# A change to a kernel

A Trainium2 kernel in raw Bass. Each change is traced through the code before it is run; then its result is given, and at the end why.

## The inputs

From the reference program:

~~~python
kernel_name = 'mk_seq_preln_d1_jaxref_r8_1b211a'
~~~

The reference program's inputs, by name, type and shape:

~~~text
L0_attn_out: float32 [8, 512, 128]
L0_attn_W_write: float32 [128, 128]
L0_attn_W_read: float32 [128, 128]
L0_attn_W_alpha: float32 [1, 128]
L0_attn_W_beta: float32 [1, 128]
L0_attn_A_log: float32 [1]
L0_attn_dt_bias: float32 [1]
L0_ffn_Wr: float32 [128, 8]
L0_ffn_br: float32 [8]
L0_ffn_W1: float32 [8, 128, 512]
L0_ffn_b1: float32 [8, 512]
L0_ffn_W2: float32 [8, 512, 128]
L0_ffn_b2: float32 [8, 128]
~~~

## The kernel

This version passes the check below. Parts that the changes do not touch are left out, as marked.

~~~python
from contextlib import ExitStack
import concourse.bass as bass
from concourse import mybir
P = 128
TILES = 4
LEVELS = 7
LN_EPS = 1e-5
TOP_P = 0.8
X_SCALE = 16.0
FAR = 1e30
RSQRT_SEED = float(0x5F3759DF)
ALU = mybir.AluOpType
# ... lines 13 to 19 left out
def preln_layer(nc, x_in, W_write, W_read, W_alpha, W_beta, A_log, dt_bias, Wr, br, W1, b1, W2, b2, out):
    B, T, D = x_in.shape
    E, _, F = W1.shape
    N = T // P
    H = B // TILES
    G = N * B
    FB = F // P
# ... lines 27 to 31 left out
    with ctx:
# ... lines 33 to 36 left out
        x_all = sb("x_all", [P, N, B, D])
# ... lines 38 to 41 left out
        w2p = sb("w2p", [P, 2, E, FB, D], F16)
# ... lines 43 to 60 left out
        after = sb("after", [P, P])
# ... lines 62 to 66 left out
        stats = sb("stats", [P, G, 6])
        mv = sb("mv", [P, G, 2])
        sc = {k: sb("sc_" + k, [P, G]) for k in
# ... lines 70 to 95 left out
        hp = [w1f[:, E // 2 * i:E // 2 * (i + 1), :].rearrange("p e f -> p (e f)").bitcast(F16).rearrange(
# ... lines 97 to 109 left out
        gates = [sb(f"gates{h}", [P, TILES, E]) for h in range(H)]
        gT = [sb(f"gT{h}", [E, TILES, P]) for h in range(H)]
        bank = [ctx.enter_context(nc.psum_tensor(f"bank{i}", [P, 512], F32)) for i in range(8)]
        tl = lambda b: bank[b][:, :].rearrange("p (t c) -> p t c", t=TILES)
# ... lines 114 to 116 left out
        ATT_FIRST = ((0, 1, 2), (4, 5, 6))
        PREP, UP, DOWN = 3, (4, 5), (6, 7)
# ... lines 119 to 122 left out
        PART = ((0, B), (B, G))
        x_landed = [sem(f"x_landed{n}") for n in range(N)]
# ... lines 125 to 131 left out
        stats_done = sem("stats_done")
        rk_made, rkT_ps, rkT_sb, z_ps = (sem(s) for s in ("rk_made", "rkT_ps", "rkT_sb", "z_ps"))
        exp_in, exp_out = sem("exp_in"), sem("exp_out")
        ld_ready, cum_ps, cols_ready = sem("ld_ready"), sem("cum_ps"), sem("cols_ready")
        base_ready = sem("base_ready")
        scale_ready, wmax_part, small_scaled = sem("scale_ready"), sem("wmax_part"), sem("small_scaled")
# ... lines 138 to 141 left out
        w1_hi, w1_lo, w2_hi, w2_lo = sem("w1_hi"), sem("w1_lo"), sem("w2_hi"), sem("w2_lo")
        m = {k: sem("moe_" + k) for k in
             ("link", "xn", "xnT_ps", "xhi", "xlo", "lg_ps", "lg", "e", "gate", "gT_ps", "gT", "b2_ps", "acc0",
              "up_ps", "hf", "hhi", "hlo", "dn_ps", "acc", "stored")}
        block = ctx.enter_context(nc.Block())
        def done(n, h, per=1, k=0):
            return n * (H * per) + (h * per + k + 1)
        def nth(n, per=1, k=0):
            return n * per + (k + 1)
        col = lambda t, n, h, i: t[:, bass.ds(n * B + (TILES * h + i), 1)]
        cols = lambda t, n, h: t[:, bass.ds(n * B + TILES * h, TILES)]
        bc = lambda a, w: a.unsqueeze(2).to_broadcast([P, TILES, w])
# ... lines 154 to 159 stand in the diff
        def _(sp):
            sp.dma_start(x_all[:, 0, :, :], x_v[0]).then_inc(x_landed[0], 16)
            for dst, src in ((wab[:, 0:1], W_alpha.rearrange("h d -> d h")), (wab[:, 1:2], W_beta.rearrange("h d -> d h")),
                             (alog[:, :], row(A_log).to_broadcast([P, 1])), (dtb[:, :], row(dt_bias).to_broadcast([P, 1])),
                             (wrf[:, :], Wr), (br_bc[:, :], row(br).to_broadcast([P, E]))):
                sp.dma_start(dst, src).then_inc(small_landed, 16)
            for n in range(1, N):
                sp.dma_start(x_all[:, n, :, :], x_v[n]).then_inc(x_landed[n], 16)
# ... lines 168 to 170 left out
            with sp.Fori(0, N) as n:
                for h in range(H):
                    sp.wait_ge(m["acc"], 2 + done(n, h, E, E - 1))
                    sp.dma_start(out_v[:, bass.ds(n, 1), TILES * h:TILES * h + TILES, :].rearrange("p a b d -> p (a b) d"),
                                 xg(n, h)).then_inc(m["stored"], 16)
            sp.wait_ge(m["stored"], 16 * N * H)
        @block.gpsimd
        def _(pool):
# ... lines 179 to 184 left out
            pool.affine_select(out=ident[:, :], in_=ident[:, :], compare_op=ALU.not_equal, fill=1.0, base=0,
# ... lines 186 to 224 left out
            def log_decays(n, h):
                for q in range(3):
                    ins = pool.tensor_tensor(ldU[h][:, q, :, :], upto[:, :].unsqueeze(1).to_broadcast([P, TILES, P]),
                                             bc(ldp[:, q, bass.ds(n * B + TILES * h, TILES)], P), ALU.mult)
                ins.then_inc(att[h]["ldU"], 1)
            def keys(n, h):
                a = att[h]
                pool.wait_ge(a["x1"], nth(n))
                pool.tensor_copy(wkx[h][:, :, :],
                                 rkT_all[:, TILES * h:TILES * h + TILES, bass.ds(n * P, P + 1)]).then_inc(a["wkx"], 1)
                log_decays(n, h)
            def first_level(n, h):
                a = att[h]
                pool.wait_ge(a["expB"], nth(n))
                pool.tensor_tensor(rkd[h][:, :, :], wkx[h][:, :, 1:P + 1], expB[h][:, :, :],
                                   ALU.mult).then_inc(a["rkd"], 1)
                pool.wait_ge(a["LT"], nth(n))
                pool.tensor_tensor(Tn[h][:, :, :], LT[h][:, :, :],
                                   join[:, 0, :].unsqueeze(1).to_broadcast([P, TILES, P]), ALU.mult).then_inc(a["tmp0"], 1)
                pool.wait_ge(a["tmp0"], nth(n))
                pool.tensor_tensor(XT[h][:, :, :], Tn[h][:, :, :],
                                   ident[:, :].unsqueeze(1).to_broadcast([P, TILES, P]), ALU.add).then_inc(a["XT0"], 1)
            pool.wait_ge(ld_ready, 3)
            log_decays(0, 1)
            for h in range(H):
# ... lines 250 to 264 stand in the diff
                     (b1r[:, :], b1.rearrange("e (c p) -> (e c) p", p=P))]
            assert len(small) == NSMALL - 6
            for dst, src in small:
# ... lines 268 to 274 left out
            act.activation(b1s[:, :, :].rearrange("p e c -> p (e c)"), bank[7][:, 0:E * FB], ACT.Copy).then_inc(b1T_sb, 1)
            def keep_rkT(n, h):
                act.wait_ge(rkT_ps, done(n, h))
                src = tl(TURN[h] if n == 0 else TURN[0])
                if n == 0:
# ... lines 280 to 291 stand in the diff
                act.activation(s2["u"][:, :, lo:hi], s2["n"][:, :, lo:hi], ACT.Exp).then_inc(act_link, 1)
                act.activation(sc["num"][:, lo:hi], sc["mb"][:, lo:hi], ACT.Exp).then_inc(exp_out, 1)
                act.wait_ge(act_link, 2 + p)
                act.activation(sc["la"][:, lo:hi], s2["u"][:, 0, lo:hi], ACT.Ln, bias=1.0).then_inc(exp_out, 1)
            def decays_exp(p):
                lo, hi = PART[p]
                act.wait_ge(cum_ps, 3 * p + 3)
                for k, name in enumerate(("dexp", "ced", "tail")):
                    act.activation(sc[name][:, lo:hi], sums(p, k, lo, hi), ACT.Exp).then_inc(exp_out, 1)
            for h in range(H):
                keep_rkT(0, h)
            gates_exp(0)
            decays_exp(0)
            act.wait_ge(cols_ready, 1)
            def scaled(dst, bk, name, n, h):
                for i in range(TILES):
                    ins = act.activation(dst[h][:, i, :], tl(bk)[:, i, :], ACT.Copy, scale=col(sc[name], n, h, i))
# ... lines 309 to 312 left out
            def att_expB(n, h, bk):
                act.wait_ge(att[h]["B_ps"], nth(n))
                act.activation(expB[h][:, :, :], tl(bk[0]), ACT.Exp).then_inc(att[h]["expB"], 1)
            def att_dec(n, h, bk):
                act.wait_ge(att[h]["D_ps"], nth(n))
                act.activation(dec[h][:, :, :], tl(bk[0]), ACT.Exp).then_inc(att[h]["dec"], 1)
# ... lines 319 to 321 left out
            def att_x0(n, h, bk):
                act.wait_ge(att[h]["X0_ps"], nth(n))
                act.activation(X[h][:, :, :], tl(bk[2]), ACT.Copy).then_inc(att[h]["X0"], 1)
            def att_xt(n, h, bk, k):
                act.wait_ge(att[h]["turn_ps"], nth(n, LEVELS - 2, k - 1))
                act.activation(XT[h][:, :, :], tl(bk[2]), ACT.Copy).then_inc(att[h]["XT"], 1)
            def att_vnew(n, h, bk):
                act.wait_ge(att[h]["VN_ps"], nth(n))
                scaled(vnew, bk[0], "beta", n, h).then_inc(att[h]["vnew"], 1)
# ... lines 331 to 340 stand in the diff
                    att_keys(n, h, bk)
                if u == 1:
                    att_expB(n, h, bk)
                if u == 3:
                    att_dec(n, h, bk)
                if u == 4:
                    att_v(n, h, bk)
                if u == 7:
# ... lines 349 to 354 stand in the diff
                    att_oT(n, h, bk)
            def prep_at(u, n, h):
                if u == 5:
                    act.wait_ge(m["xnT_ps"], done(n, h))
                    act.activation(xp[h][:, 0, :, :], tl(PREP), ACT.Copy, scale=X_SCALE).then_inc(m["xhi"], 1)
                if u == 10:
                    act.wait_ge(m["lg"], done(n, h))
                    act.activation(pe_[:, :, :], lg[:, :, :], ACT.Exp).then_inc(m["e"], 1)
                if u == 22:
# ... lines 364 to 370 stand in the diff
                    act.wait_ge(m["up_ps"], done(n, h, UNITS, u))
                    act.wait_ge(m["hlo"], done(n, h, UNITS, u))
                    act.activation(hf[u % 2], bank[UP[u % 2]][:, :], ACT.Relu, bias=b1s[:, e, c:c + 1]).then_inc(m["hf"], 1)
                    if c == 0:
                        act.wait_ge(m["dn_ps"], done(n, h, E, e))
                    act.activation(hp[e % 2][:, 0, c, :], bank[UP[u % 2]][:, :], ACT.Relu,
# ... lines 377 to 432 stand in the diff
            def link(ins):
                count[0] += 1
                ins.then_inc(dve_link, 1)
                dve.wait_ge(dve_link, count[0])
            def rsqrt(x, y, q, link):
                link(dve.tensor_scalar(y.bitcast(I32), x.bitcast(I32), -0.5, RSQRT_SEED, ALU.mult, ALU.add))
                for _ in range(3):
# ... lines 440 to 450 stand in the diff
                link(last)
            def norms(p):
                lo, hi = PART[p]
                mean, var = mv[:, lo:hi, 0], mv[:, lo:hi, 1]
                dve.tensor_scalar(s2["v"][:, 0, lo:hi], var, LN_EPS, None, ALU.add)
# ... lines 456 to 458 left out
                link(dve.scalar_tensor_tensor(sc["f"][:, lo:hi], rstd, 1e12, rn, ALU.mult, ALU.min))
                dve.tensor_scalar(sc["one"][:, lo:hi], rstd, 1.0, None, ALU.add)
                dve.scalar_tensor_tensor(sc["nmr"][:, lo:hi], mean, -1.0, rstd, ALU.mult, ALU.mult)
            def read_keys(n, h):
                if n > 0 or h > 0:
                    dve.wait_ge(rkT_ps, done(n - 1, h) if n else h)
                for i in range(TILES):
                    g = n * B + TILES * h + i
                    ins = dve.tensor_scalar(rk[h][:, i, :], x_all[:, n, TILES * h + i, :], mv[:, g, 0:1],
                                            sc["f"][:, g:g + 1], ALU.subtract, ALU.mult)
                ins.then_inc(rk_made, 1)
            def lengths(p):
                lo, hi = PART[p]
                s = sc["nrm"][:, lo:hi]
                link(dve.tensor_tensor(s, s2["v"][:, 1, lo:hi], s2["r"][:, 1, lo:hi], ALU.mult))
                link(dve.tensor_tensor(s, s, s2["r"][:, 0, lo:hi], ALU.mult))
                link(dve.tensor_scalar(s, s, 1e-12, None, ALU.max))
            def gates_in(p):
                lo, hi = PART[p]
                z, na = s2["z"][:, :, lo:hi], s2["n"][:, :, lo:hi]
                dve.wait_ge(z_ps, PART[p][1] // TILES)
                link(dve.tensor_tensor(z, zc(p, lo, hi), sc["nrm"][:, lo:hi].unsqueeze(1).to_broadcast([P, 2, hi - lo]), ALU.mult))
                dve.wait_ge(small_landed, 16 * NSMALL)
                link(dve.tensor_scalar(s2["z"][:, 0, lo:hi], s2["z"][:, 0, lo:hi], dtb[:, :], None, ALU.add))
                dve.scalar_tensor_tensor(na, z, -1.0, z, ALU.mult, ALU.min).then_inc(exp_in, 1)
                dve.tensor_scalar(sc["mb"][:, lo:hi], s2["z"][:, 1, lo:hi], 0.0, None, ALU.min).then_inc(exp_in, 1)
            def gates_out(p):
# ... lines 486 to 492 left out
                dve.tensor_scalar(s["ld"], s["la"], nega[:, :], None, ALU.mult).then_inc(ld_ready, 1)
                dve.tensor_scalar(ldp[:, 0, lo:hi], s["la"], nega[:, :], None, ALU.mult).then_inc(ld_ready, 1)
                dve.wait_ge(ld_ready, 3 * p + 2)
# ... lines 496 to 498 left out
                dve.nop().then_inc(ld_ready, 1)
# ... lines 500 to 502 left out
            def decays_out(p):
                lo, hi = PART[p]
                dve.wait_ge(exp_out, 5 * p + 5)
                dve.tensor_scalar(sc["ndexp"][:, lo:hi], sc["dexp"][:, lo:hi], -1.0, None, ALU.mult).then_inc(cols_ready, 1)
            W1_PIECES = E // 2
            def weight_max(i):
                e = 2 * (i % W1_PIECES)
                if i == 0:
                    dve.wait_ge(w1_landed, 16)
                if i == W1_PIECES:
                    dve.wait_ge(w2_landed, 16 * E)
                t = w1f[:, e:e + 2, :].rearrange("p e f -> p (e f)") if i < W1_PIECES else w2words[:, e * F:(e + 2) * F]
                dve.tensor_reduce(wmaxes[:, i:i + 1], t, AX_X, ALU.max, apply_absolute_value=True).then_inc(wmax_part, 1)
# ... lines 516 to 522 left out
            def weight_scales():
                dve.wait_ge(scale_ready, 2)
                link(dve.scalar_tensor_tensor(wmax[:, 4:5], wmax[:, 4:5], float(P), wmax[:, 7:8], ALU.mult, ALU.add))
                link(dve.tensor_scalar(wmax[:, 4:7], wmax[:, 4:7], 1e-30, None, ALU.max))
                link(dve.tensor_scalar(wmax[:, 4:7].bitcast(I32), wmax[:, 4:7].bitcast(I32), 0x7F800000, None, ALU.bitwise_and))
                link(dve.reciprocal(wmax[:, 4:7], wmax[:, 4:7]))
                link(dve.tensor_scalar(wmax[:, 4:5], wmax[:, 4:5], 2.0 ** 14 / X_SCALE, None, ALU.mult))
                link(dve.tensor_scalar(wmax[:, 5:7], wmax[:, 5:7], 2.0 ** 12, None, ALU.mult))
                dve.nop().then_inc(scale_ready, 1)
            def weight_small():
                b1c = b1s[:, :, :].rearrange("p e c -> p (e c)")
                dve.tensor_scalar(wmax[:, 0:1], wmax[:, 6:7], X_SCALE, None, ALU.mult)
                link(dve.scalar_tensor_tensor(wmax[:, 1:2], wmax[:, 4:5], X_SCALE, wmax[:, 5:6], ALU.mult, ALU.mult))
                link(dve.reciprocal(wmax[:, 0:2], wmax[:, 0:2]))
                dve.tensor_scalar(b1c, b1c, wmax[:, 4:5], X_SCALE, ALU.mult, ALU.mult).then_inc(small_scaled, 1)
                link(dve.tensor_scalar(wrp[:, 0, :], wrf[:, :], wmax[:, 6:7], None, ALU.mult))
                dve.scalar_tensor_tensor(wrp[:, 1, :], wrf[:, :], wmax[:, 6:7], wrp[:, 0, :], ALU.mult,
                                         ALU.subtract).then_inc(small_scaled, 1)
            def att_products(n, h, bk):
# ... lines 542 to 552 left out
            def att_r(n, h, bk):
                a = att[h]
                dve.wait_ge(a["WS_ps"], nth(n))
                dve.wait_ge(a["V"], nth(n))
                for i in range(TILES):
                    ins = dve.scalar_tensor_tensor(R[h][:, i, :], tl(bk[1])[:, i, :], col(sc["ndexp"], n, h, i),
                                                   V[h][:, i, :], ALU.mult, ALU.add)
                ins.then_inc(a["R"], 1)
            def att_tn(n, h, bk, k):
                a = att[h]
                dve.wait_ge(a["T_ps"], nth(n, LEVELS - 1, k - 1))
                dve.tensor_tensor(Tn[h][:, :, :], tl(bk[0]), join[:, k, :].unsqueeze(1).to_broadcast([P, TILES, P]),
                                  ALU.mult).then_inc(a["Tn"], 1)
            def att_x(n, h, bk, k):
                a = att[h]
                if k < LEVELS - 1:
                    dve.wait_ge(a["XC_ps"], nth(n, LEVELS - 2, k - 1))
                    dve.tensor_tensor(X[h][:, :, :], tl(bk[1]), X[h][:, :, :], ALU.add).then_inc(a["X"], 1)
                else:
                    dve.wait_ge(a["last_ps"], nth(n))
                    dve.tensor_tensor(XT[h][:, :, :], tl(bk[1]), XT[h][:, :, :], ALU.add).then_inc(a["A"], 1)
            def att_s(n, h, bk):
                a = att[h]
                dve.wait_ge(a["SN_ps"], nth(n))
                dve.wait_ge(a["OT_ps"], nth(n))
                for i in range(TILES):
                    ins = dve.scalar_tensor_tensor(S[h][:, i, :], S[h][:, i, :], col(sc["ced"], n, h, i),
                                                   tl(bk[1])[:, i, :], ALU.mult, ALU.add)
# ... lines 581 to 586 stand in the diff
                dve.scalar_tensor_tensor(w1p[:, 1, e, :], w1f[:, e, :], wmax[:, 4:5], w1p[:, 0, e, :], ALU.mult,
                                         ALU.subtract).then_inc(w1_lo, 1)
            def att_at(u, n, h):
                bk = ATT
                if u == 4:
                    att_products(n, h, bk)
                if u == 6:
                    att_r(n, h, bk)
                if u in T_AT:
                    att_tn(n, h, bk, T_AT.index(u) + 1)
                if u - 1 in T_AT:
                    att_x(n, h, bk, T_AT.index(u - 1) + 1)
                if u == 22:
                    att_s(n, h, bk)
                if u == 23:
                    att_x1(n, h, bk)
# ... lines 603 to 608 left out
            def prep_at(u, n, h):
# ... lines 610 to 648 left out
                if u == 6:
                    dve.wait_ge(m["xhi"], done(n, h))
                    dve.scalar_tensor_tensor(xp[h][:, 1, :, :], tl(PREP), X_SCALE, xp[h][:, 0, :, :], ALU.mult,
                                             ALU.subtract).then_inc(m["xlo"], 1)
                if u == 8:
                    dve.wait_ge(m["lg_ps"], done(n, h))
# ... lines 655 to 662 left out
                if u == 11:
                    dve.wait_ge(m["e"], done(n, h))
# ... lines 665 to 683 left out
                if u == 17:
                    prior()
                    mlink(dve.tensor_reduce(cumt[:, :, :], cmp1[:, :, :, :], AX_X, ALU.add))
# ... lines 687 to 696 left out
                if u == 21:
                    dve.wait_ge(m["gate"], done(n, h))
                    mlink(dve.tensor_scalar(gates[h][:, :, :], gate[h][:, :, :], wmax[:, 1:2], None, ALU.mult))
                if u == 26:
                    prior()
                    dve.wait_ge(m["b2_ps"], done(n, h))
                    dve.tensor_tensor(xg(n, h), tl(PREP), xg(n, h), ALU.add).then_inc(m["acc0"], 1)
# ... lines 704 to 722 stand in the diff
                        att_at(u, *attn)
                    dve.wait_ge(m["hf"], done(n, h, UNITS, u))
# ... lines 725 to 745 stand in the diff
                ins = dve.tensor_tensor(ldU[0][:, q, :, :], upto[:, :].unsqueeze(1).to_broadcast([P, TILES, P]),
# ... lines 747 to 785 stand in the diff
                between(k, 0)
# ... lines 787 to 819 stand in the diff
                pe.wait_ge(rk_made, done(n, h))
                if n > 0:
                    pe.wait_ge(rkT_sb, n * H + h)
                for i in range(TILES):
                    ins = pe.transpose(tl(TURN[h] if n == 0 else TURN[0])[:, i, :], rk[h][:, i, :], ident[:, :])
                ins.then_inc(rkT_ps, 1)
            def alpha_beta(n, h):
                pe.wait_ge(rkT_sb, done(n, h))
                for i in range(TILES):
                    g = n * B + TILES * h + i
                    ins = pe.matmul(bank[ZC[min(n, 1)]][:, 2 * g:2 * g + 2],
                                    rkT_all[:, TILES * h + i, n * P + 1:n * P + P + 1], wab[:, :], start=True, stop=True)
                ins.then_inc(z_ps, 1)
            def decay_sums(p):
                lo, hi = PART[p]
                pe.wait_ge(ld_ready, 3 * p + 1)
                for k, t in enumerate((upto, ones, after)):
                    pe.matmul(sums(p, k, lo, hi), t[:, :], sc["ld"][:, lo:hi], start=True, stop=True).then_inc(cum_ps, 1)
# ... lines 838 to 841 left out
            pe.transpose(bank[7][:, 0:E * FB], b1r[:, :], ident[0:E * FB, 0:E * FB]).then_inc(b1T_ps, 1)
            for h in range(H):
                turn_rk(0, h)
            for h in range(H):
                alpha_beta(0, h)
# ... lines 847 to 921 left out
            def att_vn(n, h, bk):
                a = att[h]
                pe.wait_ge(a["A"], nth(n))
                for i in range(TILES):
                    ins = pe.matmul(tl(bk[0])[:, i, :], XT[h][:, i, :], R[h][:, i, :], start=True, stop=True)
                ins.then_inc(a["VN_ps"], 1)
            def att_so(n, h, bk):
# ... lines 929 to 938 left out
            def att_o(n, h, bk):
# ... lines 940 to 944 left out
            def att_at(u, n, h):
                bk = ATT
                for at, stage in ((0, att_keys), (1, att_b), (2, att_gq), (3, att_d), (4, att_v), (5, att_ws), (7, att_x0),
                                  (20, att_vn), (21, att_so), (23, att_o)):
                    if u == at:
                        stage(n, h, bk)
                if u in T_AT:
                    att_t(n, h, bk, T_AT.index(u) + 1)
                if u in TURN_AT:
                    att_turn(n, h, bk, TURN_AT.index(u) + 1)
                if u - 1 in T_AT:
                    att_xc(n, h, bk, T_AT.index(u - 1) + 1)
            def prep_at(u, n, h):
                if u == 5:
                    pe.wait_ge(m["xn"], done(n, h))
                    for i in range(TILES):
                        ins = pe.transpose(tl(PREP)[:, i, :], xn[h][:, i, :], ident[:, :])
                    ins.then_inc(m["xnT_ps"], 1)
                if u == 7:
                    pe.wait_ge(m["xlo"], done(n, h))
# ... lines 965 to 970 left out
                if u == 22:
                    pe.wait_ge(m["gate"], done(n, h))
                    for i in range(TILES):
                        ins = pe.transpose(bank[PREP][0:E, i * P:(i + 1) * P], gate[h][:, i, :], ident[:, :])
                    ins.then_inc(m["gT_ps"], 1)
                if u == 24:
                    pe.wait_ge(m["gT"], done(n, h))
# ... lines 978 to 984 stand in the diff
                    pe.wait_ge(m["hhi"], done(n, h, UNITS, u))
                    for j, (a, w) in enumerate(((0, 0), (1, 0), (0, 1))):
# ... lines 987 to 1014 stand in the diff
            decay_sums(0)
            pe.wait_ge(consts, 1)
            pe.wait_ge(cols_ready, 1)
            for stage in (att_b, att_d, att_v, att_ws, att_x0):
# ... lines 1019 to 1042 stand in the diff
                    if k > 1:
                        att_turn(0, h, ATT_FIRST[h], k - 1)
                between(k, 0)
                for h in range(H):
# ... lines 1047 to 1074 stand in the diff
    import numpy as _np
    import concourse.bacc as _bacc
    from concourse import mybir as _mybir
    from concourse.bass_utils import run_bass_kernel_spmd as _run
# ... lines 1079 to 1089 left out
~~~

## The check

Each version is built for the chip and then run in the instruction-level simulator with its race detector on. The run must end, and the outputs must be finite and agree with the reference within bounds. A version can fail by a data race, a semaphore race, a deadlock, NaN or inf, wrong values, a read of memory that it has not written, or a refusal by the build. The simulator fills memory that was never written with NaN and refuses most reads of bytes that still belong to an earlier tile.

## Change 1, to the kernel above

~~~diff
--- before.py
+++ after.py
@@ -154,6 +154,9 @@
         xg = lambda n, h: x_all[:, bass.ds(n, 1), TILES * h:TILES * h + TILES, :].rearrange("p a b d -> p (a b) d")
         NSMALL = 10
         UNITS = E * FB
+        DOWN_LAG, GATHER_LAG = FB + 1, 2 * FB + 1
+        FIRST_ROUTER = ((7, 8), (9, 10, 11), (12, 13, 14), (15, 16, 17, 18), (19, 20, 21, 22), (23, 24, 25, 26))
+        LATER = {6: (0,), 7: (1,), 8: (2, 3), **{s + 5: (s,) for s in range(4, 27)}}
         T_AT = [6 + 2 * k for k in range(1, LEVELS)]
         TURN_AT = [t + 2 for t in T_AT[:-1]]
         @block.sync
@@ -250,15 +253,21 @@
                 first_level(0, h)
             pool.wait_ge(scale_ready, 1)
             pool.partition_all_reduce(wmax[:, 4:8], wmax[:, 0:4], P, RMAX).then_inc(scale_ready, 1)
+            KEYS_AFTER = 1
             for e in range(E):
                 pool.wait_ge(w2_hi, 2 * e + 2)
                 pool.tensor_tensor(w2p[:, 1, e, :, :], w2f[:, e, :, :], w2p[:, 0, e, :, :], ALU.subtract).then_inc(w2_lo, 1)
-            pool.wait_ge(rkT_sb, N * H)
-            pool.wait_ge(ld_ready, 6)
-            with pool.Fori(0, N - 1) as n:
-                for h in range(H):
-                    keys(n + 1, h)
-                    first_level(n + 1, h)
+                if e == KEYS_AFTER:
+                    pool.wait_ge(rkT_sb, N * H)
+                    pool.wait_ge(ld_ready, 6)
+                    keys(1, 0)
+            first_level(1, 0)
+            with pool.Fori(0, N - 2) as n:
+                for group in ((n + 1, 1), (n + 2, 0)):
+                    keys(*group)
+                    first_level(*group)
+            keys(N - 1, 1)
+            first_level(N - 1, 1)
         @block.scalar
         def _(act):
             small = [(wwf[:, :], W_write), (wof[:, :], W_read), (b2_sb[:, :], b2),
@@ -280,12 +289,9 @@
                     act.activation(wkx[h][:, :, 1:P + 1], src, ACT.Copy).then_inc(att[h]["wkx"], 1)
                 act.activation(rkT_all[:, TILES * h:TILES * h + TILES, n * P + 1:n * P + P + 1], src,
                                ACT.Copy).then_inc(rkT_sb, 1)
-            def base(n):
-                act.wait_ge(rk_made, done(n, H - 1))
-                for b in range(B):
-                    g = n * B + b
-                    act.activation(x_all[:, n, b, :], x_all[:, n, b, :], ACT.Identity, scale=sc["one"][:, g:g + 1],
-                                   bias=sc["nmr"][:, g:g + 1]).then_inc(base_ready, 1)
+            def base(n, h, i):
+                act.activation(xg(n, h)[:, i, :], xg(n, h)[:, i, :], ACT.Identity, scale=col(sc["one"], n, h, i),
+                               bias=col(sc["nmr"], n, h, i)).then_inc(base_ready, 1)
             def gates_exp(p):
                 lo, hi = PART[p]
                 act.wait_ge(exp_in, 2 * p + 2)
@@ -331,10 +337,12 @@
             def att_oT(n, h, bk):
                 act.wait_ge(att[h]["OT_ps"], nth(n))
                 act.activation(oT[h][:, :, :], tl(bk[2]), ACT.Copy).then_inc(att[h]["oT"], 1)
-            def split_high(e):
+            def high_1(e):
                 act.activation(w1p[:, 0, e, :], w1f[:, e, :], ACT.Copy, scale=wmax[:, 4:5]).then_inc(w1_hi, 1)
+            def high_2(e):
                 act.activation(w2p[:, 0, e, :, :], w2f[:, e, :, :], ACT.Copy, scale=wmax[:, 5:6]).then_inc(w2_hi, 1)
                 act.activation(w2f[:, e, :, :], w2f[:, e, :, :], ACT.Copy, scale=wmax[:, 5:6]).then_inc(w2_hi, 1)
+            BASE_AT = (9, 11, 13, 15)
             def att_at(u, n, h):
                 bk = ATT
                 if u == 0:
@@ -349,6 +357,8 @@
                     att_x0(n, h, bk)
                 if u in TURN_AT:
                     att_xt(n, h, bk, TURN_AT.index(u) + 1)
+                if u in BASE_AT:
+                    base(n, h, BASE_AT.index(u))
                 if u == 20:
                     att_vnew(n, h, bk)
                 if u == 21:
@@ -364,7 +374,7 @@
                     act.wait_ge(m["gT_ps"], done(n, h))
                     act.activation(gT[h][:, :, :], bank[PREP][0:E, :].rearrange("p (t c) -> p t c", t=TILES),
                                    ACT.Copy).then_inc(m["gT"], 1)
-            def slot(moe, prep, attn):
+            def slot(moe, prep, attn, before):
                 n, h = moe
                 for u in range(UNITS):
                     e, c = divmod(u, FB)
@@ -377,56 +387,64 @@
                                    bias=b1s[:, e, c:c + 1]).then_inc(m["hhi"], 1)
                     if attn:
                         att_at(u, *attn)
+                    if before is None:
+                        for stage in FIRST_ROUTER[u] if u < len(FIRST_ROUTER) else ():
+                            prep_at(stage, *moe)
                     if prep:
-                        prep_at(u, *prep)
+                        for stage in (u,) if before else LATER.get(u, ()):
+                            prep_at(stage, *prep)
             for stage in (att_keys, att_expB, att_dec, att_v, att_x0):
                 for h in range(H):
                     stage(0, h, ATT_FIRST[h])
-            base(0)
+            act.wait_ge(rk_made, H)
+            for h in range(H):
+                for i in range(TILES):
+                    base(0, h, i)
+            keep_rkT(1, 0)
             for k in range(1, LEVELS - 1):
                 for h in range(H):
                     att_xt(0, h, ATT_FIRST[h], k)
+                if k == 1:
+                    keep_rkT(1, 1)
+                    keep_rkT(2, 0)
                 if k == 2:
-                    keep_rkT(1, 0)
+                    keep_rkT(2, 1)
+                    keep_rkT(3, 0)
                 if k == 3:
-                    keep_rkT(1, 1)
+                    keep_rkT(3, 1)
                     act.wait_ge(scale_ready, 3)
                 if k == 4:
-                    keep_rkT(2, 0)
-                    split_high(0)
-                    keep_rkT(2, 1)
-                    split_high(1)
+                    high_1(0)
+                    gates_exp(1)
+                    high_1(1)
+                    high_1(2)
                 if k == 5:
-                    keep_rkT(3, 0)
-                    split_high(2)
-                    keep_rkT(3, 1)
-                    split_high(3)
+                    for e in range(3, 6):
+                        high_1(e)
+                    decays_exp(1)
             for h in range(H):
                 att_vnew(0, h, ATT_FIRST[h])
-            split_high(4)
-            for h in range(H):
+                if h == 0:
+                    high_1(6)
+                    high_1(7)
                 att_oT(0, h, ATT_FIRST[h])
-            split_high(5)
-            for u in range(UNITS):
-                if u == 5:
-                    split_high(6)
-                    split_high(7)
+            for e in range(4):
+                high_2(e)
+            for u in range(6):
                 prep_at(u, 0, 0)
-                if u == 5:
-                    gates_exp(1)
-                if u == 10:
-                    decays_exp(1)
-            for n in range(1, N):
-                base(n)
-            act.wait_ge(cols_ready, 2)
+            for e in range(4, E):
+                high_2(e)
             act.nop().then_inc(m["hhi"], 2)
             act.wait_ge(w1_lo, E)
-            act.wait_ge(w2_lo, E)
-            with act.Fori(0, N - 1) as n:
-                slot((n, 0), (n, 1), (n + 1, 0))
-                slot((n, 1), (n + 1, 0), (n + 1, 1))
-            slot((N - 1, 0), (N - 1, 1), None)
-            slot((N - 1, 1), None, None)
+            act.wait_ge(w2_lo, 2)
+            act.wait_ge(cols_ready, 2)
+            slot((0, 0), (0, 1), (1, 0), None)
+            with act.Fori(0, N - 2) as n:
+                slot((n, 1), (n + 1, 0), (n + 1, 1), (n, 0))
+                slot((n + 1, 0), (n + 1, 1), (n + 2, 0), (n, 1))
+            slot((N - 2, 1), (N - 1, 0), (N - 1, 1), (N - 2, 0))
+            slot((N - 1, 0), (N - 1, 1), None, (N - 2, 1))
+            slot((N - 1, 1), None, None, (N - 1, 0))
         @block.vector
         def _(dve):
             count = [0]
@@ -440,11 +458,11 @@
                     link(dve.scalar_tensor_tensor(q, y, -0.5, y, ALU.mult, ALU.mult))
                     link(dve.tensor_tensor(q, q, x, ALU.mult))
                     link(dve.scalar_tensor_tensor(y, q, 1.5, y, ALU.add, ALU.mult))
-            def statistics(p):
-                for n in range(PART[p][0] // B, PART[p][1] // B):
-                    dve.wait_ge(x_landed[n], 16)
-                    for b in range(B):
-                        dve.bn_stats(stats[:, n * B + b, :], x_all[:, n, b, :]).then_inc(stats_done, 1)
+            def statistics(n):
+                dve.wait_ge(x_landed[n], 16)
+                for b in range(B):
+                    dve.bn_stats(stats[:, n * B + b, :], x_all[:, n, b, :]).then_inc(stats_done, 1)
+            def moments(p):
                 dve.wait_ge(stats_done, PART[p][1])
                 for g in range(*PART[p]):
                     last = dve.bn_aggr(mv[:, g, :], stats[:, g, :])
@@ -581,6 +599,7 @@
                 ins.then_inc(a["S"], 1)
             def att_x1(n, h, bk):
                 dve.wait_ge(att[h]["O_ps"], nth(n))
+                dve.wait_ge(base_ready, done(n, h, TILES, TILES - 1))
                 dve.tensor_tensor(xg(n, h), tl(bk[0]), xg(n, h), ALU.add).then_inc(att[h]["x1"], 1)
             def split_low(e):
                 dve.wait_ge(w1_hi, e + 1)
@@ -704,19 +723,20 @@
                     assert cnt[0] <= LINKS
                     if cnt[0] < LINKS:
                         dve.nop().then_inc(m["link"], LINKS - cnt[0])
-            def slot(moe, prep, attn):
+            def gather(group, e, i):
+                n, h = group
+                if i == 0:
+                    dve.wait_ge(m["dn_ps"], 2 + done(n, h, E, e))
+                    if e == 0:
+                        dve.wait_ge(m["acc0"], done(n, h))
+                    else:
+                        dve.wait_ge(m["acc"], 2 + done(n, h, E, e - 1))
+                ins = dve.scalar_tensor_tensor(xg(n, h)[:, i, :], tl(DOWN[e % 2])[:, i, :], gates[h][:, i, e:e + 1],
+                                               xg(n, h)[:, i, :], ALU.mult, ALU.add)
+                if i == TILES - 1:
+                    ins.then_inc(m["acc"], 1)
+            def slot(moe, prep, attn, before):
                 n, h = moe
-                def gather(e, i):
-                    if i == 0:
-                        dve.wait_ge(m["dn_ps"], 2 + done(n, h, E, e))
-                        if e == 0:
-                            dve.wait_ge(m["acc0"], done(n, h))
-                        else:
-                            dve.wait_ge(m["acc"], 2 + done(n, h, E, e - 1))
-                    ins = dve.scalar_tensor_tensor(xg(n, h)[:, i, :], tl(DOWN[e % 2])[:, i, :], gates[h][:, i, e:e + 1],
-                                                   xg(n, h)[:, i, :], ALU.mult, ALU.add)
-                    if i == TILES - 1:
-                        ins.then_inc(m["acc"], 1)
                 for u in range(UNITS):
                     e, c = divmod(u, FB)
                     if attn:
@@ -725,21 +745,27 @@
                     dve.wait_ge(m["hhi"], 2 + done(n, h, UNITS, u))
                     dve.tensor_tensor(hp[e % 2][:, 1, c, :], hf[u % 2], hp[e % 2][:, 0, c, :],
                                       ALU.subtract).then_inc(m["hlo"], 1)
-                    if e >= 2:
-                        gather(e - 2, c)
+                    if u >= GATHER_LAG:
+                        gather(moe, *divmod(u - GATHER_LAG, TILES))
+                    elif before:
+                        gather(before, *divmod(UNITS + u - GATHER_LAG, TILES))
+                    if before is None:
+                        for stage in FIRST_ROUTER[u] if u < len(FIRST_ROUTER) else ():
+                            prep_at(stage, *moe)
                     if prep:
-                        prep_at(u, *prep)
-                for e in (E - 2, E - 1):
-                    for i in range(TILES):
-                        gather(e, i)
+                        for stage in (u,) if before else LATER.get(u, ()):
+                            prep_at(stage, *prep)
             for h in range(H):
                 dve.nop().then_inc(att[h]["x1"], 1)
             statistics(0)
+            moments(0)
             norms(0)
             for h in range(H):
                 read_keys(0, h)
             lengths(0)
+            statistics(1)
             gates_in(0)
+            statistics(2)
             gates_out(0)
             dve.wait_ge(tri_ready, 1)
             for q in range(3):
@@ -747,39 +773,43 @@
                                         bc(ldp[:, q, 0:TILES], P), ALU.mult)
             ins.then_inc(att[0]["ldU"], 1)
             decays_out(0)
-            statistics(1)
+            statistics(3)
+            moments(1)
             norms(1)
+            weight_max(0)
             dve.wait_ge(zero_done, 1 + H + H)
             for h in range(H):
                 dve.nop().then_inc(att[h]["S"], 1)
             def between(k, part):
-                if k <= 2:
-                    weight_max(4 * k - 4 + 2 * part)
-                    weight_max(4 * k - 3 + 2 * part)
-                if k == 3:
+                if k <= 3:
+                    read_keys(k, part)
+                    weight_max(2 * k + part)
+                if k == 4:
                     if part == 0:
                         weight_bounds()
-                    read_keys(1, part)
-                if k == 4 and part == 0:
-                    weight_scales()
-                if k == 4 and part == 1:
-                    weight_small()
-                    read_keys(2, 0)
+                        lengths(1)
+                    else:
+                        weight_scales()
                 if k == 5:
                     if part == 0:
-                        read_keys(2, 1)
+                        gates_in(1)
+                        weight_small()
                         split_low(0)
                     else:
-                        read_keys(3, 0)
                         split_low(1)
-                if k == 6 and part == 0:
-                    read_keys(3, 1)
-                    split_low(2)
-                if k == 6 and part == 1:
-                    split_low(3)
-            for stage in (att_products, att_r):
-                for h in range(H):
-                    stage(0, h, ATT_FIRST[h])
+                        split_low(2)
+                if k == 6:
+                    if part == 0:
+                        gates_out(1)
+                        split_low(3)
+                    else:
+                        split_low(4)
+                        split_low(5)
+            for h in range(H):
+                att_products(0, h, ATT_FIRST[h])
+            for h in range(H):
+                att_r(0, h, ATT_FIRST[h])
+            weight_max(1)
             for k in range(1, LEVELS):
                 for h in range(H):
                     att_tn(0, h, ATT_FIRST[h], k)
@@ -787,33 +817,28 @@
                 for h in range(H):
                     att_x(0, h, ATT_FIRST[h], k)
                 between(k, 1)
-            for h in range(H):
-                att_s(0, h, ATT_FIRST[h])
-            lengths(1)
-            split_low(4)
-            dve.wait_ge(base_ready, B)
-            for h in range(H):
-                att_x1(0, h, ATT_FIRST[h])
-            for u in range(UNITS):
-                if u == 5:
-                    gates_in(1)
-                    split_low(5)
-                if u == 7:
-                    split_low(6)
-                    split_low(7)
-                if u == 10:
-                    gates_out(1)
-                if u == 12:
-                    decays_out(1)
+            att_s(0, 0, ATT_FIRST[0])
+            decays_out(1)
+            att_x1(0, 0, ATT_FIRST[0])
+            split_low(6)
+            for u in range(4):
                 prep_at(u, 0, 0)
-            dve.wait_ge(base_ready, G)
+            att_s(0, 1, ATT_FIRST[1])
+            prep_at(4, 0, 0)
+            att_x1(0, 1, ATT_FIRST[1])
+            split_low(7)
+            prep_at(6, 0, 0)
             dve.nop().then_inc(m["hlo"], 2)
             dve.nop().then_inc(m["acc"], 2)
-            with dve.Fori(0, N - 1) as n:
-                slot((n, 0), (n, 1), (n + 1, 0))
-                slot((n, 1), (n + 1, 0), (n + 1, 1))
-            slot((N - 1, 0), (N - 1, 1), None)
-            slot((N - 1, 1), None, None)
+            slot((0, 0), (0, 1), (1, 0), None)
+            with dve.Fori(0, N - 2) as n:
+                slot((n, 1), (n + 1, 0), (n + 1, 1), (n, 0))
+                slot((n + 1, 0), (n + 1, 1), (n + 2, 0), (n, 1))
+            slot((N - 2, 1), (N - 1, 0), (N - 1, 1), (N - 2, 0))
+            slot((N - 1, 0), (N - 1, 1), None, (N - 2, 1))
+            slot((N - 1, 1), None, None, (N - 1, 0))
+            for q in range(UNITS - GATHER_LAG, UNITS):
+                gather((N - 1, 1), *divmod(q, TILES))
         @block.tensor
         def _(pe):
             def turn_rk(n, h):
@@ -978,7 +1003,19 @@
                     for i in range(TILES):
                         ins = pe.matmul(tl(PREP)[:, i, :], gT[h][:, i, :], b2_sb[:, :], start=True, stop=True)
                     ins.then_inc(m["b2_ps"], 1)
-            def slot(moe, prep, attn):
+            def down(group, e, i):
+                n, h = group
+                if i == 0:
+                    pe.wait_ge(m["hlo"], 2 + done(n, h, UNITS, e * FB + FB - 1))
+                    pe.wait_ge(m["acc"], done(n, h, E, e))
+                for c in range(FB):
+                    for j, (a, w) in enumerate(((0, 0), (0, 1), (1, 0))):
+                        ins = pe.matmul(tl(DOWN[e % 2])[:, i, :], hp[e % 2][:, a, c, i * P:(i + 1) * P],
+                                        w2p[:, w, e, c, :], start=(c == 0 and j == 0),
+                                        stop=(c == FB - 1 and j == 2))
+                if i == TILES - 1:
+                    ins.then_inc(m["dn_ps"], 1)
+            def slot(moe, prep, attn, before):
                 n, h = moe
                 def up(u):
                     e, c = divmod(u, FB)
@@ -987,28 +1024,23 @@
                         ins = pe.matmul(bank[UP[u % 2]][:, :], w1p[:, w, e, c * P:(c + 1) * P],
                                         xp[h][:, a, :, :].rearrange("p t c -> p (t c)"), start=(j == 0), stop=(j == 2))
                     ins.then_inc(m["up_ps"], 1)
-                def down(e, i):
-                    if i == 0:
-                        pe.wait_ge(m["hlo"], 2 + done(n, h, UNITS, e * FB + FB - 1))
-                        pe.wait_ge(m["acc"], done(n, h, E, e))
-                    for c in range(FB):
-                        for j, (a, w) in enumerate(((0, 0), (0, 1), (1, 0))):
-                            ins = pe.matmul(tl(DOWN[e % 2])[:, i, :], hp[e % 2][:, a, c, i * P:(i + 1) * P],
-                                            w2p[:, w, e, c, :], start=(c == 0 and j == 0),
-                                            stop=(c == FB - 1 and j == 2))
-                    if i == TILES - 1:
-                        ins.then_inc(m["dn_ps"], 1)
                 for u in range(UNITS):
                     e, c = divmod(u, FB)
                     up(u)
                     if attn:
                         att_at(u, *attn)
+                    if before is None:
+                        for stage in FIRST_ROUTER[u] if u < len(FIRST_ROUTER) else ():
+                            prep_at(stage, *moe)
                     if prep:
-                        prep_at(u, *prep)
-                    if e >= 1:
-                        down(e - 1, c)
-                for i in range(TILES):
-                    down(E - 1, i)
+                        for stage in (u,) if before else LATER.get(u, ()):
+                            prep_at(stage, *prep)
+                    if before is None and u == DOWN_LAG:
+                        pe.wait_ge(w2_lo, E)
+                    if u >= DOWN_LAG:
+                        down(moe, *divmod(u - DOWN_LAG, TILES))
+                    elif before:
+                        down(before, *divmod(UNITS + u - DOWN_LAG, TILES))
             for stage in (att_keys, att_gq):
                 for h in range(H):
                     stage(0, h, ATT_FIRST[h])
@@ -1019,24 +1051,27 @@
                 for h in range(H):
                     stage(0, h, ATT_FIRST[h])
             def between(k, part):
-                if (k, part) == (3, 1):
+                if (k, part) == (1, 1):
                     turn_rk(1, 0)
-                if (k, part) == (4, 0):
+                if (k, part) == (2, 0):
                     alpha_beta(1, 0)
                     turn_rk(1, 1)
-                if (k, part) == (4, 1):
+                if (k, part) == (2, 1):
                     alpha_beta(1, 1)
-                if (k, part) == (5, 0):
                     turn_rk(2, 0)
-                if (k, part) == (5, 1):
+                if (k, part) == (3, 0):
                     alpha_beta(2, 0)
                     turn_rk(2, 1)
-                if (k, part) == (6, 0):
+                if (k, part) == (3, 1):
                     alpha_beta(2, 1)
                     turn_rk(3, 0)
-                if (k, part) == (6, 1):
+                if (k, part) == (4, 0):
                     alpha_beta(3, 0)
                     turn_rk(3, 1)
+                if (k, part) == (4, 1):
+                    alpha_beta(3, 1)
+                if (k, part) == (6, 1):
+                    decay_sums(1)
             for k in range(1, LEVELS):
                 for h in range(H):
                     att_t(0, h, ATT_FIRST[h], k)
@@ -1047,28 +1082,24 @@
                     att_xc(0, h, ATT_FIRST[h], k)
                 between(k, 1)
             for h in range(H):
-                att_vn(0, h, ATT_FIRST[h])
-            alpha_beta(3, 1)
-            for stage in (att_so, att_o):
-                for h in range(H):
+                for stage in (att_vn, att_so, att_o):
                     stage(0, h, ATT_FIRST[h])
-            for u in range(UNITS):
-                if u == 5:
-                    pe.wait_ge(small_scaled, 2)
-                if u == 8:
-                    decay_sums(1)
-                prep_at(u, 0, 0)
+            pe.wait_ge(small_scaled, 2)
+            prep_at(5, 0, 0)
             for h in range(H):
                 pe.wait_ge(att[h]["x1"], 1 + nth(0))
             pe.wait_ge(w1_lo, E)
-            pe.wait_ge(w2_lo, E)
             pe.wait_ge(cols_ready, 2)
             pe.nop().then_inc(m["dn_ps"], 2)
-            with pe.Fori(0, N - 1) as n:
-                slot((n, 0), (n, 1), (n + 1, 0))
-                slot((n, 1), (n + 1, 0), (n + 1, 1))
-            slot((N - 1, 0), (N - 1, 1), None)
-            slot((N - 1, 1), None, None)
+            slot((0, 0), (0, 1), (1, 0), None)
+            with pe.Fori(0, N - 2) as n:
+                slot((n, 1), (n + 1, 0), (n + 1, 1), (n, 0))
+                slot((n + 1, 0), (n + 1, 1), (n + 2, 0), (n, 1))
+            slot((N - 2, 1), (N - 1, 0), (N - 1, 1), (N - 2, 0))
+            slot((N - 1, 0), (N - 1, 1), None, (N - 2, 1))
+            slot((N - 1, 1), None, None, (N - 1, 0))
+            for q in range(UNITS - DOWN_LAG, UNITS):
+                down((N - 1, 1), *divmod(q, TILES))
 _INS = ['L0_attn_out', 'L0_attn_W_write', 'L0_attn_W_read', 'L0_attn_W_alpha', 'L0_attn_W_beta', 'L0_attn_A_log',
         'L0_attn_dt_bias', 'L0_ffn_Wr', 'L0_ffn_br', 'L0_ffn_W1', 'L0_ffn_b1', 'L0_ffn_W2', 'L0_ffn_b2']
 def kernel(**inputs):
~~~

### Trace

1. Hunks in order.
 - Constants: `DOWN_LAG`, `GATHER_LAG`, `FIRST_ROUTER`, `LATER`.
 - Pool: `keys(1, 0)` moves into the w2 loop, and the loop is re-paired as `(n+1,1),(n+2,0)`.
 - Act: `base` becomes per tile, inside the slots at u=9,11,13,15. `split_high` is split into `high_1`/`high_2`. The prologue is reordered, and the pre-loop wait becomes `w2_lo, 2`.
 - DVE: `statistics`/`moments` split, `att_x1` waits `base_ready`, `gather` runs across slots, `between` is reordered, tail added.
 - PE: `down` runs across slots, `between` is earlier, `wait_ge(w2_lo, E)` moves to u==DOWN_LAG, tail added.
 - Act, DVE and PE peel slot (0,0).

2. Sizes. `gather(e - 2, c)` in the old code used c as a tile index, so FB=TILES=4. `range(1, N)` with keys up to `(3,1)` gives N=4. B=8 and H=2. With `W1_PIECES = E // 2` and pieces 0..7, E=8, UNITS=32. So DOWN_LAG=5, GATHER_LAG=9. LATER's last key is 26+5=31, inside the slot.

3. Do all router stages run once? For (0,0), FIRST_ROUTER gives 7..26. The prologue gives act 0..5, PE 5, DVE 0..4 and 6. DVE stage 5 is not called; the DVE lines before `if u == 6` are left out, so whether stage 5 has work is unseen. PE and act act at stage 5 on `xn`, so a producer by stage 4 is what the printed text suggests. LATER covers 0..26 for (0,1), starting at u=6, after stage 26 of (0,0) at u=5; the shared link counter keeps group order.

4. Key prologue, act against PE and DVE.
 - `keep_rkT(1, 0)` needs rkT_ps 3. PE's `turn_rk(1, 0)` at (1,1) needs rk_made 3, which DVE's `read_keys(1,0)` at (1,0) gives. DVE there needs only T_ps k=1, and PE's `att_xc` k=1 does not need act's XT. It closes.
 - Act k=1 waits turn 1, issued by PE in k=2 before (2,0). `keep_rkT(1,1)` is fed at (2,0), `keep_rkT(2,0)` at (2,1), where PE's `att_xc` k=2 needs XT 1, already copied.
 - Act k=2 and k=3 repeat this; `keep_rkT(3,1)` is fed at (4,0) from `read_keys(3,1)` at (3,1). No cycle.
 - The TURN[0] bank is protected by `pe.wait_ge(rkT_sb, n * H + h)`.

5. Does act hang on `scale_ready, 3` or `gates_exp(1)`? Weight pieces: 0 and 1 before the loop, then 2k and 2k+1 for k=1..3, so all eight exist at `weight_bounds` in (4,0). `weight_scales` at (4,1) follows `att_x` k=4, which needs XT 3, copied before the wait. `gates_exp(1)` waits on `gates_in(1)` at (5,0), where z_ps must be 8; `alpha_beta(3,1)` at (4,1) follows `keep_rkT(3,1)`. DVE reaches (5,0) through T_ps k=5 only. `split_low(0)` needs w1_hi 1, from `high_1(0)` before the gates.

6. `decays_exp(1)` in act k=5 needs cum_ps 6 from PE (6,1), hence ld_ready 4 from `gates_out(1)` at (6,0), hence exp_out 7 from `gates_exp(1)`. PE's `att_xc` k=6 needs XT 5, copied first in act k=5. DVE's `split_low(3..5)` need `high_1(3..5)`, which precede the decays. `decays_out(1)` needs exp_out 10, after `att_s(0,0)`, and `att_s` needs vnew from act after the decays. Acyclic.

7. PSUM bank 3. Could `prep_at(5,0,0)` overwrite sums or rkT still being read? The definitions of `TURN`, `ZC` and `sums` are left out. PE waits `xn`, DVE makes it after `decays_out(1)`, which waits for every act exponential. So those readers have finished whatever the bank. Banks 4..6 used by ATT_FIRST[1] are released by the x1 waits; bank 7 is released by `cols_ready, 2`.

8. `base` in place. `base(0,h,i)` needs read_keys of trip 0: `act.wait_ge(rk_made, H)`. Later trips: act observed rkT_ps for (3,1), PE issued that after rk_made 8, and `norms(1)` precedes those on DVE. Counts: 8 for trip 0; group (1,0) ends at 12, and `done(1,0,4,3)` is 1·8+0+4=12; (3,1) gives 32. Act does them by u=15, DVE adds at u=23. Scale and bias are [P,1] pointers through `col`, as `scaled` already uses.

9. Down and gather counts. PE `down(e,0)` at u=4e+5 waits hlo of unit 4e+3 and acc e+1, where 2 are prefilled, so gather e-2, finished by DVE at u=4e+4. Act at u=4e waits dn_ps e+1, i.e. down e-2, whose last tile q=4e-5 is issued by PE at u=4e after `att_at` and `prep_at`. Can PE block there on act's same unit? u=20: `att_vn` waits A, from DVE u=19. u=12 and 16: turns and T need DVE's X of u-1. u=24: gT comes from act u=22. u=12 in the first slot: stage 7 needs xlo from DVE u=11. None waits on act's current unit.

10. Slot boundary: act u=0 needs down 6 of the previous group, q=27, issued at PE u=0 after `att_keys`, whose wkx comes from Pool after an older x1. DVE gathers 23..31 at u=0..8, PE downs 27..31 at u=0..4. Gather (6,0) at u=1 needs dn_ps from PE u=0. Since E is even, the DOWN parity continues. Tails: PE 27..31, DVE 23..31; down 7 needs gather 5 ending at q=23, DVE's first tail item. The store waits on acc, still issued in group order.

11. Reuse of `gates[0]`: the next writer is stage 21 of (n+1,0) in slot (n,1); the old group's gathers end at u=8, and DVE waits on `acc` past them at u=13. `xp[0]` is rewritten at u=5 after slot (n,0)'s ups, ordered by act's up_ps waits.

12. w2. Pool takes `w2_hi` 2e+2, act raises two per e. At e=1 Pool stops for x1[0]=2, rkT_sb 8, ld_ready 6, none of which depends on later `high_2` calls. `first_level(1,0)` follows all w2_lo, so PE's wait at u=5 is met. Pool loop: (1,1),(2,0),(2,1),(3,0), then (3,1): complete.

13. `act.wait_ge(w2_lo, 2)`: does `hf` overlay w2f? The lines are left out. Two hf tiles of 512 fp32 would equal two experts of w2f, matching the 2. The old DVE router ran without any w2_lo wait, so no router scratch visibly depends on it. w1f, seen overlaid by `hp`, is guarded by `act.wait_ge(w1_lo, E)`.

14. The first slot overlaps router (0,0) with attention (1,0), both h=0, which steady trips never do; a hidden overlay between them would matter, but none is printed. FIRST_ROUTER order holds: e from act u=1, gT_ps and gT at u=4, b2_ps at u=5, gather at u=9.

15. Forecast: no fault closes on the printed lines. The riskiest new access is the in-place `base` inside the slots, closed by `dve.wait_ge(base_ready, done(n, h, TILES, TILES - 1))`. The remaining doubt is overlays and DVE stage 5 in left-out lines. A pass is expected.

Verdict before the run: it passes the check (chance of passing: 76 in 100).

### Result

The version read memory that it had not written, or went out of bounds.

~~~text
RuntimeError: Attempt to read data for sbuf tensor xp0 (id: 96) accessed memory that's uninitialized
~~~

## Trying a fix

The message names `xp0`, which is `xp[0]`, read before it was written. Its slice 0 comes from act stage 5 and its slice 1 from DVE stage 6, which then raises `xlo`. The matmuls of `up` in slot (0,0) read both slices, the second one with a=1, behind only the prefilled `hhi`. PE used to run stage 7, which waits `xlo`, before any slot. The change cut its prologue to `prep_at(5, 0, 0)`, and FIRST_ROUTER puts stage 7 after `up(0)`. The remaining PE waits do not help: DVE calls `split_low(7)`, which makes `w1_lo` 8, and `att_x1(0, 1)` before `prep_at(6, 0, 0)`. PE has to wait for `xlo` 1 before the first slot. That also covers slice 0, since stage 6 waits `xhi`. Later groups run stage 7 a slot ahead of their first `up`.

~~~diff
--- before.py
+++ after.py
@@ -1087,4 +1087,5 @@
             pe.wait_ge(small_scaled, 2)
             prep_at(5, 0, 0)
+            pe.wait_ge(m["xlo"], done(0, 0))
             for h in range(H):
                 pe.wait_ge(att[h]["x1"], 1 + nth(0))
~~~

With the wait, both slices of `xp[0]` are written before `up(0)`. It adds no cycle: DVE stage 6 needs act's `xhi`, act needs `xnT_ps` from PE stage 5, already issued, and DVE's earlier waits need nothing from PE's slots. The next `xlo` increment follows `hf` of unit 11, so it is ordered after this wait. What remains is a second fault behind this one, likely an overlay in left-out lines or a prologue ordering. Chance of passing: 82 in 100.

The patched version passed the check.

The run confirms that the `xlo` wait ahead of the first slot removes the uninitialised read; the patched version was not run on a chip. The wait cures the fault and adds no order beyond what `up(0)` needs: PE gives up only starting that matmul group before DVE stage 6 ends. The second fault that the forecast kept as its remaining risk, an overlay in left-out lines or a prologue ordering, did not show. The printed code shows no second place to mend.

## Why change 1 failed

The rule is that a read on another engine has to be ordered after its write, for example by a wait on the writer's increment or on an increment made behind such a wait. Before the change, PE's stage 7 wait on `xlo` in the prologue protected every later read of what group (0, 0) keeps in that tile; later groups have their own stage 7 wait.

On a chip (not run) the result could be wrong too: the Trainium skill's architecture page says engines run in parallel, ordered only by semaphores, so the matmul could take stale SBUF bytes.

The trace in hindsight. Step 14 went wrong: "FIRST_ROUTER order holds" compared router stages with each other and with the gather, not with the `up(0)` that precedes them in the same loop trip. Step 3 listed stage 7 as run once, without asking what its `pe.wait_ge(m["xlo"], done(n, h))` had protected before it moved. Step 11 asked when `xp[0]` is rewritten, not who fills it before its first read.

The printed PE slot calls `up(u)` before `for stage in FIRST_ROUTER[u]`. Listing PE's waits between the router prologue and the slot (`small_scaled`, `xn` inside stage 5, `x1`, `w1_lo`, `cols_ready`) would have shown none on `xlo`. Group (0, 1) is safe: its stage 7 sits at u=12 of the slot before its own. Step 15's "no fault closes on the printed lines" was false, since the printed lines alone show this one. It also ranked `base` as the riskiest access; its closing wait stands, but the first read of `xp[0]` was riskier.

To carry over. When a prologue stage moves inside a loop body, list the waits it carried and check that each still precedes the first read it protected, including reads issued earlier in the same trip.
